# A change to a kernel

A Trainium2 kernel in raw Bass. Each change is traced through the code before it is run; then its result is given, and at the end why.

## The inputs

The reference program's inputs, by name, type and shape:

~~~text
x: float32 [3125, 256]
src: int32 [103125]
dst: int32 [103125]
edge_attr_8: float32 [103125, 8]
edge_weight: float32 [103125]
L0_gnn_Wq: float32 [256, 256]
L0_gnn_Wk: float32 [256, 256]
L0_gnn_Wv: float32 [256, 256]
L0_gnn_Wo: float32 [256, 256]
L0_ffn_router_w1: float32 [256, 128]
L0_ffn_router_b1: float32 [128]
L0_ffn_router_w2: float32 [128, 6]
L0_ffn_router_b2: float32 [6]
L0_ffn_expert_w1: float32 [6, 256, 256]
L0_ffn_expert_b1: float32 [6, 256]
L0_ffn_expert_w2: float32 [6, 256, 256]
L0_ffn_expert_b2: float32 [6, 256]
L0_ffn_expert_w3: float32 [6, 256, 256]
L0_ffn_expert_b3: float32 [6, 256]
L1_gnn_weight: float32 [256, 256]
L1_gnn_attn_l: float32 [4, 64]
L1_gnn_attn_r: float32 [4, 64]
L1_ffn_Wr: float32 [256, 8]
L1_ffn_br: float32 [8]
L1_ffn_W1: float32 [8, 256, 256]
L1_ffn_b1: float32 [8, 256]
L1_ffn_g1: float32 [8, 256]
L1_ffn_be1: float32 [8, 256]
L1_ffn_m1: float32 [8, 256]
L1_ffn_v1: float32 [8, 256]
L1_ffn_W2: float32 [8, 256, 256]
L1_ffn_b2: float32 [8, 256]
L1_ffn_g2: float32 [8, 256]
L1_ffn_be2: float32 [8, 256]
L1_ffn_m2: float32 [8, 256]
L1_ffn_v2: float32 [8, 256]
L1_ffn_Wo: float32 [8, 256, 256]
L1_ffn_bo: float32 [8, 256]
L2_gnn_W: float32 [2, 128, 256]
L2_gnn_b: float32 [2, 128]
L2_gnn_a: float32 [2, 256]
L2_ffn_weight: float32 [256, 256]
L2_ffn_bias: float32 [256]
L3_gnn_W: float32 [256, 256]
L3_gnn_b: float32 [256]
L3_ffn_gamma: float32 [256]
L3_ffn_beta: float32 [256]
L3_ffn_Wr: float32 [256, 8]
L3_ffn_br: float32 [8]
L3_ffn_W1: float32 [8, 256, 512]
L3_ffn_b1: float32 [8, 512]
L3_ffn_W2: float32 [8, 512, 256]
L3_ffn_b2: float32 [8, 256]
~~~

## The kernel

This version passes the check below. Parts that the changes do not touch are left out, as marked.

~~~python
# ... lines 1 to 6 stand in the diff
ALU = mybir.AluOpType
ACT = mybir.ActivationFunctionType
AX = mybir.AxisListType
P = 128
N = 3125
F = 256
E = 103125
TILES = -(-N // P)
NP = TILES * P
GROUP = 5
GROUPS = TILES // GROUP
# ... lines 18 to 22 left out
    def sb(self, name, shape, dt=fp32):
        return self.ctx.enter_context(self.nc.sbuf_tensor(f"{self.name}_{name}", shape, dt))
    def ps(self, name, shape, dt=fp32):
        return self.ctx.enter_context(self.nc.psum_tensor(f"{self.name}_{name}", shape, dt))
    def sem(self, name):
        self.sems.append(self.nc.alloc_semaphore(f"{self.name}_{name}"))
        return self.sems[-1]
# ... lines 30 to 32 left out
def rows(dram, g, n):
    return dram[bass.ds(g * n, n), :].rearrange("(t p) d -> p t d", p=P)
# ... lines 35 to 38 left out
def projection_phase(nc, name, ident_dram, a_dram, w_drams, out_drams, res_dram=None, bias_dram=None,
                     dots=(), beside=None, normalize=None, kept=None, rows_to=None, numbers=None, ahead=()):
# ... lines 41 to 46 left out
        ident = s.sb("ident", [P, P])
        w = s.sb("w", [P, 2, row])
        bias = s.sb("bias", [P, row]) if bias_dram is not None else None
# ... lines 50 to 52 left out
        stats = s.sb("stats", [P, GROUP, 6])
        mv = s.sb("mv", [P, GROUP, 2])
        std = s.sb("std", [P, GROUP])
        rstd = s.sb("rstd", [P, GROUP])
        epsb = s.sb("epsb", [P, 1])
        xn = [s.sb(f"xn{v}", [P, GROUP, F]) for v in range(2)]
# ... lines 59 to 62 left out
        po = [s.ps(f"po{i}", [P, 1024]) for i in range(2)]
# ... lines 64 to 72 left out
        eps_set = s.sem("eps_set")
        a_loaded = [s.sem(f"a_loaded{g}") for g in range(GROUPS)]
        res_loaded = s.sem("res_loaded")
        var_ready = s.sem("var_ready")
        std_ready = s.sem("std_ready")
        xn_ready = s.sem("xn_ready")
        turned = s.sem("turned")
        xT_ready = s.sem("xT_ready")
# ... lines 81 to 85 left out
        gather_rows, normalize_group = normalize(s, a_loaded) if normalize else (None, None)
        def tiles_of(g):
            return slice(g * GROUP, (g + 1) * GROUP)
# ... lines 89 to 138 left out
                def deviation(g):
                    if g < GROUPS and not normalize:
                        act.wait_ge(var_ready, g + 1)
                        act.activation(std[:], mv[:, :, 1], ACT.Sqrt, bias=epsb[:, 0:1]).then_inc(std_ready, 1)
# ... lines 143 to 168 left out
                def product(g, t):
                    at = g * GROUP + t
                    if at >= 2:
                        pe.wait_ge(tile_out, at - 1)
                    for n0, n1 in cuts:
                        for k in range(2):
                            last = nc.tensor.matmul(po[at % 2][:, n0:n1], xT[g % 2][:, t, k, :], w[:, k, n0:n1],
                                                    start=(k == 0), stop=(k == 1))
                    last.then_inc(product_ready, 1)
# ... lines 178 to 220 left out
                def measure(g):
                    if kept is None:
                        dve.wait_ge(a_loaded[g], 16)
                    for t in range(GROUP):
                        dve.bn_stats(stats[:, t, :], a[:, g * GROUP + t, :])
                    dve.drain()
                    for t in range(GROUP):
                        last = dve.bn_aggr(mv[:, t, :], stats[:, t, :])
                    last.then_inc(var_ready, 1)
                def scale(g):
                    if g >= 2:
                        dve.wait_ge(turned, g - 1)
                    if normalize:
                        normalize_group(dve, g, xn[g % 2], xn_ready)
                        return
                    dve.wait_ge(std_ready, g + 1)
                    dve.reciprocal(rstd[:], std[:])
                    dve.drain()
                    for t in range(GROUP):
                        last = dve.tensor_scalar(xn[g % 2][:, t, :], a[:, g * GROUP + t, :], mv[:, t, 0:1], rstd[:, t:t + 1],
                                                 ALU.subtract, ALU.mult)
                    last.then_inc(xn_ready, 1)
                def take(g, t):
                    at = g * GROUP + t
                    dve.wait_ge(product_ready, at + 1)
                    if t == 0 and g >= 2 and rows_to is None:
                        dve.wait_ge(stored[g % 2], 16 * len(out_drams) * (g // 2))
                    src, to = po[at % 2][:, 0:row], og[g % 2][:, t, :] if rows_to is None else rows_to[:, at, :]
                    if bias is None and res is not None and res_dram is not None:
                        dve.tensor_tensor(to, src, res[:, at, :], ALU.add).then_inc(tile_out, 1)
                    elif bias is None:
                        dve.tensor_copy(to, src).then_inc(tile_out, 1)
                    elif res_dram is not None:
                        dve.tensor_tensor(to, src, bias[:], ALU.add)
                        dve.drain()
                        dve.tensor_tensor(to, to, res[:, at, :], ALU.add).then_inc(tile_out, 1)
                    else:
                        dve.tensor_tensor(to, src, bias[:], ALU.add).then_inc(tile_out, 1)
                def prepare(g):
                    if not normalize:
                        measure(g)
                    scale(g)
# ... lines 263 to 283 left out
    Ex, _, H = w1.shape
    MB = H // P
    halves = [(0, 3), (3, GROUP)]
# ... lines 287 to 294 left out
        ident = s.sb("ident", [P, P])
# ... lines 296 to 304 left out
        epsb = s.sb("epsb", [P, 2])
# ... lines 306 to 311 left out
        stats = s.sb("stats", [P, GROUP, 6])
        mv = s.sb("mv", [P, GROUP, 2])
        std = s.sb("std", [P, GROUP])
        rstd = s.sb("rstd", [P, GROUP])
        xn = s.sb("xn", [P, GROUP, F])
        all_xT = s.sb("all_xT", [P, 2, NP])
# ... lines 318 to 327 left out
        pA = s.ps("pA", [P, 4, 512])
# ... lines 329 to 332 left out
        weights_loaded = [s.sem(f"weights_loaded{e}") for e in range(Ex)]
        bias_loaded = s.sem("bias_loaded")
        pool_set = s.sem("pool_set")
# ... lines 336 to 340 left out
        var_ready = s.sem("var_ready")
        std_ready = s.sem("std_ready")
        xn_ready = s.sem("xn_ready")
        turned = s.sem("turned")
        xT_ready = s.sem("xT_ready")
        logits_ready = s.sem("logits_ready")
# ... lines 347 to 360 left out
        loads = [(ident[:], ident_dram), (rw[:], router[0].rearrange("(k p) n -> p k n", p=P)), (rb[:], across(router[1], Ex))]
# ... lines 362 to 364 left out
        def tiles_of(g):
            return slice(g * GROUP, (g + 1) * GROUP)
# ... lines 367 to 399 left out
                def deviation(g):
                    act.wait_ge(var_ready, g + 1)
                    act.activation(std[:], mv[:, :, 1], ACT.Sqrt, bias=epsb[:, 0:1]).then_inc(std_ready, 1)
                def copy_turned(i):
                    act.wait_ge(turned, i + 1)
                    act.activation(all_xT[:, :, i * P:(i + 1) * P], turned_in(i).rearrange("p (k n) -> p k n", k=2),
                                   ACT.Copy).then_inc(xT_ready, 1)
                def exponentials(g):
                    act.wait_ge(shifted, g + 1)
                    act.activation(ex[:], z2[:], ACT.Exp).then_inc(exp_ready, 1)
                def hidden(g, e, layer):
                    j = HID * g + made(e, layer, 0) - MB
                    for t0, t1 in halves:
                        for m in range(MB):
                            act.wait_ge(hidden_product, j + 1)
                            act.activation((h1, h2)[layer][:, m, t0 * P:t1 * P], pA[:, j % 4, 0:(t1 - t0) * P],
                                           hidden_act[layer][0], bias=hb[layer][:, e, m:m + 1],
                                           scale=hs[layer][:, e, m:m + 1]).then_inc(hidden_ready, 1)
                            j += 1
# ... lines 419 to 640 left out
PAIR = 2 * P
REGION = NP + PAIR
SLABS = 3
# ... lines 644 to 650 stand in the diff
    KC = 2 if deep else MB
    HID = MB + 2 * deep
    BLOCKS = TILES + Ex
    routed = len(router) == 4
    cuts = [0, 5, 10, 15, 20, 23, 25] if slab else [0, 5, 10, 15, 20, 25]
    parts = list(zip(cuts, cuts[1:]))
    PARTS = len(parts)
    norms = 2 if inner_norm else 1
    exps = 2 if gate == "softmax_top2_softmax" else 1
    with ExitStack() as ctx:
# ... lines 661 to 666 stand in the diff
            wa = s.sb("wa", [P, Ex, 2, H])
# ... lines 668 to 672 left out
        ones = s.sb("ones", [P, P])
# ... lines 674 to 680 left out
        if routed:
            if not kept:
                rw1 = s.sb("rw1", [P, 2, P])
                rb1 = s.sb("rb1", [P, 1])
                rw2 = s.sb("rw2", [P, Ex])
            rh = s.sb("rh", [P, GROUP * P])
# ... lines 687 to 691 left out
        epsb = s.sb("epsb", [P, 1])
# ... lines 693 to 699 stand in the diff
        rstd = s.sb("rstd", [P, GROUP])
        all_xT = s.sb("all_xT", [P, 2, GROUP * P])
        steps = s.sb("steps", [P, Ex, Ex], i32)
        prior = s.sb("prior", [P, Ex, Ex])
# ... lines 704 to 712 left out
        region = s.sb("region", [P, Ex], i32)
        regionf = s.sb("regionf", [P, Ex])
        offset = s.sb("offset", [P, GROUP + 1, Ex])
        spot_all = s.sb("spot", [P, GROUP, Ex])
        place = s.sb("place", [P, 2, TILES])
# ... lines 718 to 724 left out
        count = s.sb("count", [P, BLOCKS + 1], i32)
        countf = s.sb("countf", [P, BLOCKS + 1])
# ... lines 727 to 735 left out
        xs = s.sb("xs", [P, 2, ROW])
# ... lines 737 to 752 left out
        pA = [s.ps(f"pA{j}", [P, 512]) for j in range(4)]
# ... lines 754 to 759 stand in the diff
        late_loaded = [s.sem(f"late_loaded{e}") for e in range(Ex)]
# ... lines 761 to 767 left out
        cells_cleared = s.sem("cells_cleared")
# ... lines 769 to 774 stand in the diff
        turned = s.sem("turned")
        xT_ready = s.sem("xT_ready")
        router_hidden = s.sem("router_hidden")
        router_act = s.sem("router_act")
        logits_ready = s.sem("logits_ready")
# ... lines 780 to 784 left out
        place_ready = s.sem("place_ready")
# ... lines 786 to 799 left out
        consts = [(ident[:], ident_dram), (earlier[:], before_dram), (rb[:], across(router[-1], Ex))]
# ... lines 801 to 805 left out
        if inner_norm:
            consts += [(gamma[:], across(inner_norm[0], F)), (beta[:], across(inner_norm[1], F))]
        weights = [(wa[:, e], w1[e].rearrange("(k p) n -> p k n", p=P)) for e in range(Ex)]
        weights += [(wb[:, e], w2[e].rearrange("(k p) n -> p k n", p=P)) for e in range(Ex)] if deep else []
# ... lines 810 to 818 stand in the diff
            return parts[i][1] - parts[i][0]
        def halves(i):
            n = size(i)
            return ((0, 3), (3, n)) if n > 3 else ((0, n),)
        HALVES = [sum(len(halves(j)) for j in range(i)) for i in range(PARTS + 1)]
        def blocks_of(eng, run, loaded=None):
            for e in range(Ex):
                if loaded:
                    eng.wait_ge(loaded[e], 16)
# ... lines 828 to 832 left out
        def clear_rows(eng, experts):
            eng.wait_ge(zero_set, 1)
            eng.wait_ge(rows_counted, 1)
            for e in experts:
                n = eng.value_load(rows_of[0:1, e:e + 1], min_val=0, max_val=NP)
                eng.dma_start(sorted_dram[bass.ds(n + e * REGION, PAIR), :].rearrange("(a p) n -> p a n", p=P),
                              zero[:].rearrange("p (a n) -> p a n", a=1).to_broadcast([P, 2, ROW])).then_inc(cleared, 16)
        def block_total(eng):
            return eng.value_load(total[0:1, 0:1], min_val=1, max_val=BLOCKS)
        with nc.Block() as block:
            @block.sync
            def _(sp):
                def store_base(g):
                    sp.dma_start(rows(out_dram, g, GROUP * P), x[:, tiles_of(g), :]).then_inc(base_stored, 16)
                def load_slab(j):
                    if j >= SLABS:
                        sp.wait_ge(slab_summed, j - SLABS + 1)
# ... lines 850 to 860 stand in the diff
                    load_slab(3)
                for to, of in weights:
                    sp.dma_start(to, of, allow_slow_non_contiguous=True).then_inc(weights_loaded, 16)
# ... lines 864 to 871 left out
                if not kept:
                    for e in range(Ex):
                        sp.dma_start(wc[:, e], w3[e].rearrange("(k p) n -> p k n", p=P)).then_inc(late_loaded[e], 16)
                if slab:
                    sp.wait_ge(base_ready, TILES)
# ... lines 877 to 883 stand in the diff
                    sp.wait_ge(pool_set, 1)
                    for late_rows in clear[1]:
                        sp.dma_start(late_rows.rearrange("(p n m) a -> p n (m a)", p=P, m=clear[0].shape[1]),
# ... lines 887 to 893 left out
                with sp.Fori(0, block_total(sp) + 1) as b:
# ... lines 895 to 897 left out
                    sp.dma_start(xs[:], sorted_dram[bass.ds(row, PAIR), :].rearrange("(a p) n -> p a n", p=P))\
# ... lines 899 to 906 stand in the diff
                    sp.wait_ge(cells_cleared, 16 * len(clear[1]))
# ... lines 908 to 913 stand in the diff
                pool.iota(steps[:], [[-1, Ex], [1, Ex]], base=0, channel_multiplier=0)
                pool.iota(region[:], [[REGION, Ex]], base=0, channel_multiplier=0)
                pool.iota(count[:], [[1, BLOCKS + 1]], base=0, channel_multiplier=0)
                pool.iota(nodes[:], [[-P, TILES]], base=NP - 1, channel_multiplier=-1)
                pool.iota(beyond[:], [[0, 1]], base=1, channel_multiplier=1, allow_small_or_imprecise_dtypes=True)
                pool.drain().then_inc(pool_set, 1)
# ... lines 920 to 942 left out
                wait_apart(scattered, 16 * 2 * TILES)
# ... lines 944 to 957 stand in the diff
                            act.wait_ge(var_ready, norms * step + i + 1)
                            act.activation(std[:, 0:n], mv[:, 0:n, 1], ACT.Sqrt, bias=epsb[:, 0:1]).then_inc(std_ready, 1)
                    if step > 0 and (not slab or step == PARTS - 2):
                        exponentials(step - 1)
                    if step < PARTS:
                        act.wait_ge(turned, step + 1)
                        if step > 0:
                            act.wait_ge(logits_ready, step)
# ... lines 966 to 979 left out
                def run(e, b):
                    for j in range(HID):
                        act.wait_ge(hidden_product, b * HID + (j + 1))
                        if j < MB:
                            to, bias = h1[:, j, :], ha[:, e, j:j + 1]
                        else:
                            to, bias = h2[:, j - MB, :], hb[:, e, j - MB:j - MB + 1]
                        act.activation(to, pA[j][:, 0:PAIR], act_1, bias=bias).then_inc(hidden_ready, 1)
                blocks_of(act, run)
            @block.tensor
# ... lines 990 to 1006 stand in the diff
                            for k in range(2):
# ... lines 1008 to 1018 stand in the diff
                            for k in range(2):
                                last = nc.tensor.matmul(logits, all_xT[:, k, t * P:(t + 1) * P], rw[:, k, :],
                                                        start=(k == 0), stop=(k == 1))
                    last.then_inc(logits_ready, 1)
                def count_group(g):
                    pe.wait_ge(best_ready, g + 1)
# ... lines 1025 to 1032 stand in the diff
                        pe.wait_ge(slab_loaded[j % SLABS], 16 * (j // SLABS))
# ... lines 1034 to 1041 left out
                if slab:
# ... lines 1043 to 1055 left out
                    count_group(PARTS - 2)
                    turn_group(PARTS - 1)
# ... lines 1058 to 1063 stand in the diff
                            turn_group(step)
                            route_group(step)
# ... lines 1066 to 1103 left out
            def _(dve):
                def norm(g):
# ... lines 1106 to 1108 left out
                    for i in range(norms):
# ... lines 1110 to 1122 left out
                        if i == 1:
                            dve.drain()
                            every = [P, n, F]
# ... lines 1126 to 1130 left out
                        last.then_inc(xn_ready, 1)
                        dve.drain()
                def choose(g):
                    mine, n = of_part(g), size(g)
                    wide, pairs = [P, n, Ex], [P, n, Ex, Ex]
                    z, z2, ex, top, both = (v[:, 0:n] for v in (z_all, z2_all, ex_all, top_all, both_all))
                    over, same, numbered = (v[:, 0:n] for v in (over_all, same_all, numbered_all))
# ... lines 1138 to 1144 stand in the diff
                        dve.tensor_reduce(top, z, AX.X, ALU.max)
                        dve.drain()
                        dve.tensor_tensor(z2, z, over_experts(top), ALU.subtract).then_inc(shifted, 1)
# ... lines 1148 to 1189 left out
                def put(g):
                    mine, n = of_part(g), size(g)
# ... lines 1192 to 1200 stand in the diff
                    if g == PARTS - 1:
# ... lines 1202 to 1213 left out
                def plan():
# ... lines 1215 to 1246 left out
                    dve.drain()
# ... lines 1248 to 1261 stand in the diff
                    dve.drain()
                    dve.scalar_tensor_tensor(x[:, j, :], value[:], 0.0, x[:, j, :], ALU.max, ALU.add)
                    dve.drain().then_inc(base_ready, 1)
                if slab:
                    dve.wait_ge(slab_bias_loaded, 16)
                    for j in range(TILES):
# ... lines 1268 to 1278 left out
                        elif j == TILES - 2:
                            choose(PARTS - 2)
                    norm(PARTS - 1)
# ... lines 1282 to 1287 stand in the diff
                            norm(step)
                        if step > 1:
# ... lines 1290 to 1293 left out
                def copy_turned(b):
                    dve.wait_ge(xs_turned, b + 2)
                    dve.tensor_copy(xT[:].rearrange("p k n -> p (k n)"), pX[:, 0:2 * PAIR]).then_inc(xs_ready, 1)
                    dve.tensor_copy(side[:], xs[:, :, F:ROW]).then_inc(xs_read, 1)
                    dve.drain()
# ... lines 1299 to 1328 left out
                if weights:
                    dve.wait_ge(weights_loaded, 16 * len(weights))
# ... lines 1331 to 1336 stand in the diff
    p = "L0_ffn_"
    Ex, _, H = a[p + "expert_w1"].shape
    x, ident, earlier = sb("x", [P, TILES, F]), sb("ident", [P, P]), sb("earlier", [P, P])
    wa, wb, wc = (sb(n, [P, Ex, 2, F]) for n in ("wa", "wb", "wc"))
    bc, ha, hb = sb("bc", [P, Ex, F]), sb("ha", [P, Ex, H // P]), sb("hb", [P, Ex, 2])
    rw1, rb1, rw2, rb = sb("rw1", [P, 2, P]), sb("rb1", [P, 1]), sb("rw2", [P, Ex]), sb("rb", [P, Ex])
    loads = [(ident[:], a["ident"]), (earlier[:], a["before"]), (rb[:], across(a[p + "router_b2"], Ex)),
             (rw1[:], a[p + "router_w1"].rearrange("(k p) n -> p k n", p=P)),
             (rb1[:], a[p + "router_b1"].rearrange("(p a) -> p a", a=1)), (rw2[:], a[p + "router_w2"])]
    loads += [(to[:, e], a[f"{p}expert_w{i}"][e].rearrange("(k p) n -> p k n", p=P))
              for i, to in ((1, wa), (2, wb), (3, wc)) for e in range(Ex)]
# ... lines 1348 to 1359 stand in the diff
                    [(ACT.Relu, *(a[p + n + str(i)] for n in ("b", "g", "be", "m", "v"))) for i in (1, 2)],
                    a[p + "W2"], a[p + "Wo"], a[p + "bo"], beside)
def ffn3(nc, a, x, slab, out, by_expert):
    p = "L3_ffn_"
    sparse_moe_phase(nc, "ffn3", a["ident"], a["before"], x, out, by_expert, (a[p + "Wr"], a[p + "br"]),
                     "top2_softmax", a[p + "W1"], ACT.Gelu, a[p + "b1"], None, None, a[p + "W2"], a[p + "b2"],
                     inner_norm=(a[p + "gamma"], a[p + "beta"]), slab=slab)
R = 8
SETS = 4
# ... lines 1369 to 1374 left out
BUCKETS = P
# ... lines 1376 to 1378 left out
STATE = MSG + HEADS
# ... lines 1380 to 1407 left out
        bias = edges[:].bitcast(fp32)[:, mine, :, 1:EDGE]
# ... lines 1409 to 1419 left out
        before = s.sb("before", [P, P])
        ones = s.sb("ones", [P, P])
# ... lines 1422 to 1450 left out
        offset = s.sb("offset", [P, BUCKETS])
# ... lines 1452 to 1460 left out
        ident = s.sb("ident", [P, P])
        w = s.sb("w", [P, 2, 3 * F])
        rows_in = [s.sb(f"rows_in{v}", [P, GROUP, F]) for v in range(2)]
        stats = s.sb("stats", [P, GROUP, 6])
        mv = s.sb("mv", [P, GROUP, 2])
        std = s.sb("std", [P, GROUP])
        rstd = s.sb("rstd", [P, GROUP])
        epsb = s.sb("epsb", [P, 1])
        xn = [s.sb(f"xn{v}", [P, GROUP, F]) for v in range(2)]
# ... lines 1470 to 1474 left out
        po = [s.ps(f"po{v}", [P, 1024]) for v in range(2)]
        ends_loaded = s.sem("ends_loaded")
        before_loaded = s.sem("before_loaded")
        pool_set = s.sem("pool_set")
# ... lines 1479 to 1484 left out
        place_ready = s.sem("place_ready")
# ... lines 1486 to 1493 left out
        var_ready = s.sem("var_ready")
        std_ready = s.sem("std_ready")
        xn_ready = s.sem("xn_ready")
        turned = s.sem("turned")
        xT_ready = s.sem("xT_ready")
# ... lines 1499 to 1504 left out
        def tiles_of(g):
            return slice(g * GROUP, (g + 1) * GROUP)
# ... lines 1507 to 1565 left out
                def copy_turned(g):
                    act.wait_ge(turned, g + 1)
                    if g >= 2:
                        act.wait_ge(product_ready, GROUP * (g - 1))
                    act.activation(xT[g % 2][:].rearrange("p t k n -> p (t k n)"), tp[:, 0:2 * GROUP * P],
                                   ACT.Copy).then_inc(xT_ready, 1)
                def take(g, t):
                    at = g * GROUP + t
                    act.wait_ge(product_ready, at + 1)
                    if t == 0 and g >= 2:
                        act.wait_ge(stored[g % 2], 32 * (g // 2))
                    to = og[g % 2][:, t, :].rearrange("p (h d) -> p h d", d=HD + 1)
                    act.activation(to[:, :, 0:HD], po[at % 2][:, 0:3 * F].rearrange("p (h d) -> p h d", d=HD),
                                   ACT.Copy).then_inc(tile_out, 1)
# ... lines 1580 to 1612 left out
                def product(g, t):
                    at = g * GROUP + t
                    if at >= 2:
                        pe.wait_ge(tile_out, at - 1)
                    for n0, n1 in ((0, 512), (512, 3 * F)):
                        for k in range(2):
                            last = nc.tensor.matmul(po[at % 2][:, n0:n1], xT[g % 2][:, t, k, :], w[:, k, n0:n1],
                                                    start=(k == 0), stop=(k == 1))
                    last.then_inc(product_ready, 1)
# ... lines 1622 to 1649 left out
                def measure(g):
                    dve.wait_ge(rows_loaded[g], 16)
                    for t in range(GROUP):
                        dve.bn_stats(stats[:, t, :], rows_in[g % 2][:, t, :])
                    dve.drain()
                    for t in range(GROUP):
                        last = dve.bn_aggr(mv[:, t, :], stats[:, t, :])
                    last.then_inc(var_ready, 1)
                def scale(g):
                    if g >= 2:
                        dve.wait_ge(turned, g - 1)
                    dve.wait_ge(std_ready, g + 1)
                    dve.reciprocal(rstd[:], std[:])
                    dve.drain()
                    for t in range(GROUP):
                        last = dve.tensor_scalar(xn[g % 2][:, t, :], rows_in[g % 2][:, t, :], mv[:, t, 0:1], rstd[:, t:t + 1],
                                                 ALU.subtract, ALU.mult)
                    last.then_inc(xn_ready, 1)
                    dve.drain()
# ... lines 1669 to 1817 left out
        ident = s.sb("ident", [P, P])
# ... lines 1819 to 1969 left out
def overflow_phase(nc, name, perm, counts, edges_dram, kv_dram, q_dram, state_dram):
    with ExitStack() as ctx:
# ... lines 1972 to 1974 left out
        state = s.sb("state", [P, STATE])
# ... lines 1976 to 1985 left out
        weight = s.sb("weight", [P, 2, HEADS])
# ... lines 1987 to 2006 left out
        with nc.Block() as block:
# ... lines 2008 to 2040 left out
            def _(dve):
# ... lines 2042 to 2045 left out
                def tile(t, n, base):
# ... lines 2047 to 2056 left out
                    with dve.Fori(0, n * R) as i:
# ... lines 2058 to 2086 left out
                        dve.tensor_tensor(sums, sums, prod[:].rearrange("p (h d) -> p h d", h=HEADS), ALU.add)
# ... lines 2088 to 2095 stand in the diff
        for k in range(TILES):
            pool.indirect_dma_start(out=raw[:, k, :], out_offset=None, in_=state_dram[0:NP, :],
                                    in_offset=rows_at(place[:, k:k + 1])).then_inc(loaded[k // GROUP], 16)
    def normalize(dve, g, to, ready):
        if g == 0:
            dve.tensor_scalar(degree[:], natural[:, :, 1], 0.0, None, ALU.is_gt)
        dve.wait_ge(loaded[g], 16 * GROUP)
# ... lines 2103 to 2121 left out
    low, high, weight = slots[:, 0], slots[:, 1], slots[:, 2]
# ... lines 2123 to 2240 left out
        ident = s.sb("ident", [P, P])
# ... lines 2242 to 2257 left out
        pool_set = s.sem("pool_set")
# ... lines 2259 to 2300 left out
                def gather_rows(k):
                    if k < TILES:
                        for to, at in ((left, left_at), (right_rows, right_at)):
                            pool.indirect_dma_start(out=to[:, k, :], out_offset=None, in_=xt_dram,
                                                    in_offset=rows_at(at[:, k:k + 1])).then_inc(neighbours_loaded, 16)
# ... lines 2306 to 2400 left out
        weight = s.sb("weight", [P, 1])
# ... lines 2402 to 2516 left out
        x_loaded = s.sem("x_loaded")
# ... lines 2518 to 2658 left out
def build_program(nc, a, out):
    def dram(name, shape, dt=fp32):
        return nc.dram_tensor(name, shape, dt, kind="Internal").ap()
    ident = a["ident"]
    order = dram("order", (NP, 4), i32)
    kv, q = dram("kv", (NP, 2 * MSG)), dram("q", (NP, MSG))
    state = dram("state", ((TILES + 1) * P, STATE))
    xs = [a["x"]] + [dram(f"x{i}", (NP, F)) for i in range(1, 6)]
    xt = dram("xt", (NP, F + 8))
    by_expert = dram("by_expert", (8 * REGION, ROW))
# ... lines 2669 to 2672 left out
    with nc.sbuf_tensor("perm", [P, ALL_TILES, 4], i32) as perm, \
            nc.sbuf_tensor("counts", [1, ALL_TILES * 2], i32) as counts, \
            nc.sbuf_tensor("main_bodies", [P, TILES], fp32) as main_bodies, \
            nc.sbuf_tensor("place", [P, TILES], i32) as place, \
            nc.sbuf_tensor("natural", [P, TILES, 2], i32) as natural:
        with nc.sbuf_tensor("edges", [P, TILES, SLOTS, EDGE], i32) as edges, \
                nc.sbuf_tensor("scratch", [P, 3, BUCKETS, TILES], fp32) as scratch, \
                nc.sbuf_tensor("first", [P, ALL_BODIES], fp32) as first, \
                nc.sbuf_tensor("piece_of", [P, ALL_BODIES], i32) as piece_of, \
                nc.sbuf_tensor("tile_of", [P, ALL_BODIES], i32) as tile_of, \
                nc.sbuf_tensor("groups", [P, 1], i32) as groups:
# ... lines 2684 to 2689 left out
        late_rows = [t[DENSE * P * NP:TILES * P * NP, :] for t in tables]
        with nc.sbuf_tensor("cell_at", [P, 2, LATE, SLOTS], i32) as cell_at, \
# ... lines 2692 to 2700 stand in the diff
                    projection_phase(nc, "xt", ident, xs[2], [a["L1_gnn_weight"]], [xt],
# ... lines 2702 to 2708 left out
        with nc.sbuf_tensor("h", [P, TILES, F + 4], fp32) as h, nc.sbuf_tensor("number", [P, 2, NP], fp32) as number:
# ... lines 2710 to 2712 left out
    with nc.sbuf_tensor("x6", [P, TILES, F], fp32) as x6, nc.sbuf_tensor("hw", [P, TILES, F], fp32) as hw, \
            nc.sbuf_tensor("slabs", [P, SLABS, TILES * P], fp32) as slabs:
# ... lines 2715 to 2761 left out
~~~

## The check

Each version is built for the chip and then run in the instruction-level simulator with its race detector on. The run must end, and the outputs must be finite and agree with the reference within bounds. A version can fail by a data race, a semaphore race, a deadlock, NaN or inf, wrong values, a read of memory that it has not written, or a refusal by the build. The simulator fills memory that was never written with NaN and refuses most reads of bytes that still belong to an earlier tile.

## Change 1, to the kernel above

~~~diff
--- before.py
+++ after.py
@@ -1,6 +1,7 @@
 import concourse.bass as bass
 from concourse import mybir
 from contextlib import ExitStack
+from dataclasses import dataclass
 fp32 = mybir.dt.float32
 i32 = mybir.dt.int32
 bf16 = mybir.dt.bfloat16
@@ -644,7 +645,7 @@
 ROW = F + 4
 TARGET_ROW, CHOICE, AHEAD, SHARE = F, F + 1, F + 2, F + 3
 def sparse_moe_phase(nc, name, ident_dram, before_dram, x_dram, out_dram, sorted_dram, router, gate, w1, act_1, b1,
-                     w2, b2, w3, b3, inner_norm=None, slab=None, clear=None, kept=None):
+                     w2, b2, w3, b3, inner_norm=None, slab=None, clear=None, kept=None, project=None):
     Ex, _, H = w1.shape
     MB = H // P
     deep = w2 is not None
@@ -661,6 +662,10 @@
         s = Scope(nc, ctx, name)
         if kept:
             x, ident, earlier, wa, wb, wc, bc, ha, hb, rw1, rb1, rw2, rb = kept
+            raw = s.sb("raw", [P, TILES, STATE])
+            ow = s.sb("ow", [P, 2, F])
+            oxn = [s.sb(f"oxn{v}", [P, GROUP, F]) for v in range(2)]
+            oxT = [s.sb(f"oxT{v}", [P, GROUP, 2, P]) for v in range(2)]
         else:
             ident = s.sb("ident", [P, P])
             earlier = s.sb("earlier", [P, P])
@@ -693,7 +698,10 @@
         zero = s.sb("zero", [P, ROW])
         if not slab and not kept:
             x = s.sb("x", [P, TILES, F])
-        xn = s.sb("xn", [P, TILES, ROW])
+        if kept:
+            xn = raw[:].rearrange("p t d -> p (t d)")[:, 0:TILES * ROW].rearrange("p (t d) -> p t d", d=ROW)
+        else:
+            xn = s.sb("xn", [P, TILES, ROW])
         stats = s.sb("stats", [P, GROUP, 6])
         mv = s.sb("mv", [P, GROUP, 2])
         std = s.sb("std", [P, GROUP])
@@ -754,6 +762,13 @@
         pX = s.ps("pX", [P, 3 * 512])
         pS = s.ps("pS", [P, 512])
         x_loaded = [s.sem(f"x_loaded{g}") for g in range(GROUPS)]
+        projection_loaded = s.sem("projection_loaded")
+        raw_loaded = [s.sem(f"raw_loaded{g}") for g in range(GROUPS)]
+        oxn_ready = s.sem("oxn_ready")
+        oxn_turned = s.sem("oxn_turned")
+        oxT_ready = s.sem("oxT_ready")
+        projected = s.sem("projected")
+        x_ready = s.sem("x_ready")
         const_loaded = s.sem("const_loaded")
         weights_loaded = s.sem("weights_loaded")
         weights_used = s.sem("weights_used")
@@ -769,6 +784,7 @@
         all_added = s.sem("all_added")
         xs_read = s.sem("xs_read")
         pool_set = s.sem("pool_set")
+        eps_set = s.sem("eps_set")
         var_ready = s.sem("var_ready")
         std_ready = s.sem("std_ready")
         xn_ready = s.sem("xn_ready")
@@ -810,9 +826,17 @@
         weights += [(bc[:].rearrange("p e f -> p (e f)"), across(b3.rearrange("e f -> (e f)"), Ex * F))]
         weights += [(ha[:], b1)] + ([(hb[:], b2)] if deep else [])
         if kept:
-            consts, weights = [], []
+            consts, weights = project.loads[:6], project.loads[6:]
+            gather_rows, normalize_rows = project.rows(s, raw, raw_loaded)
+            po = [pA[3][:, 0:F], pS[:, 0:F]]
         def tiles_of(g):
             return slice(g * GROUP, (g + 1) * GROUP)
+        def logits_of(g):
+            at = g % 2 * 64 if kept else 0
+            return (pA[2] if kept else pA[2 + g % 2])[:, at:at + size(g) * Ex]
+        def counts_of(g, every):
+            at = 128 + every * 128 if kept else every * 256
+            return (pA[2] if kept else pS)[:, at:at + size(g) * Ex]
         def of_part(i):
             return slice(*parts[i])
         def size(i):
@@ -850,11 +874,14 @@
                     sp.dma_start(slabs[:, j % SLABS, :], weight_slabs[j, :, :]).then_inc(slab_loaded[j % SLABS], 16)
                 if slab:
                     sp.dma_start(slab_bc[:], across(slab_bias, F)).then_inc(slab_bias_loaded, 16)
-                elif not kept:
+                elif kept:
+                    sp.dma_start(x[:, tiles_of(0), :], rows(x_dram, 0, GROUP * P)).then_inc(x_loaded[0], 16)
+                    sp.dma_start(ow[:], project.weight.rearrange("(k p) n -> p k n", p=P)).then_inc(projection_loaded, 16)
+                else:
                     sp.dma_start(x[:, tiles_of(0), :], rows(x_dram, 0, GROUP * P)).then_inc(x_loaded[0], 16)
                 for to, of in consts:
                     sp.dma_start(to, of, allow_slow_non_contiguous=True).then_inc(const_loaded, 16)
-                if not slab and not kept:
+                if not slab:
                     for g in range(1, GROUPS):
                         sp.dma_start(x[:, tiles_of(g), :], rows(x_dram, g, GROUP * P)).then_inc(x_loaded[g], 16)
                 if slab:
@@ -877,7 +904,9 @@
                     store_base(GROUPS - 1)
                 else:
                     for g in range(GROUPS):
-                        if not kept:
+                        if kept:
+                            sp.wait_ge(x_ready, GROUP * (g + 1))
+                        else:
                             sp.wait_ge(x_loaded[g], 16)
                         store_base(g)
                 if clear:
@@ -899,8 +928,8 @@
                         .then_inc(xs_loaded, 16)
                 sp.wait_ge(base_stored, 16 * GROUPS)
                 sp.wait_ge(all_added, 1)
+                sp.wait_ge(weights_loaded, 16 * len(weights))
                 if not kept:
-                    sp.wait_ge(weights_loaded, 16 * len(weights))
                     for e in range(Ex):
                         sp.wait_ge(late_loaded[e], 16)
                 if clear:
@@ -908,6 +937,9 @@
             @block.gpsimd
             def _(pool):
                 pool.memset(epsb[:], EPS)
+                if kept:
+                    pool.drain().then_inc(eps_set, 1)
+                    gather_rows(pool)
                 pool.memset(ones[:], 1.0)
                 if clear:
                     pool.memset(clear[0][:], 0.0)
@@ -944,14 +976,50 @@
                 pool.sem_inc(all_added, 1)
             @block.scalar
             def _(act):
-                act.wait_ge(pool_set, 1)
+                if not kept:
+                    act.wait_ge(pool_set, 1)
                 if consts:
                     act.wait_ge(const_loaded, 16 * len(consts))
+                if kept:
+                    act.wait_ge(eps_set, 1)
                 def exponentials(g):
                     for i in range(exps):
                         act.wait_ge(shifted, exps * g + i + 1)
                         act.activation(ex_all[:, 0:size(g)], z2_all[:, 0:size(g)], ACT.Exp).then_inc(exp_ready, 1)
-                for step in range(PARTS + 1):
+                def copy_projected(g):
+                    act.wait_ge(oxn_turned, g + 1)
+                    if g >= 2:
+                        act.wait_ge(projected, GROUP * (g - 1))
+                    act.activation(oxT[g % 2][:].rearrange("p t k n -> p (t k n)"), pX[:, 0:2 * GROUP * P],
+                                   ACT.Copy).then_inc(oxT_ready, 1)
+                def deviation(g):
+                    act.wait_ge(var_ready, g + 1)
+                    act.activation(std[:], mv[:, :, 1], ACT.Sqrt, bias=epsb[:, 0:1]).then_inc(std_ready, 1)
+                def copy_turned(g):
+                    act.wait_ge(turned, g + 1)
+                    if g > 0:
+                        act.wait_ge(logits_ready, g)
+                    act.activation(all_xT[:].rearrange("p k (t n) -> p t k n", n=P),
+                                   pX[:, 0:2 * GROUP * P].rearrange("p (t k n) -> p t k n", k=2, n=P),
+                                   ACT.Copy).then_inc(xT_ready, 1)
+                def hidden(g):
+                    for i, (t0, t1) in enumerate(halves(g)):
+                        act.wait_ge(router_hidden, HALVES[g] + i + 1)
+                        act.activation(rh[:, t0 * P:t1 * P], pA[i][:, 0:(t1 - t0) * P], ACT.Relu,
+                                       bias=rb1[:, 0:1]).then_inc(router_act, 1)
+                if kept:
+                    copy_projected(0)
+                    for g in range(GROUPS + 1):
+                        if g > 0:
+                            copy_turned(g - 1)
+                            hidden(g - 1)
+                        if g + 1 < GROUPS:
+                            copy_projected(g + 1)
+                        if g < GROUPS:
+                            deviation(g)
+                        if g > 0:
+                            exponentials(g - 1)
+                for step in range(0 if kept else PARTS + 1):
                     if step < PARTS:
                         n = size(step)
                         for i in range(norms):
@@ -990,17 +1058,20 @@
             def _(pe):
                 if not slab and consts:
                     pe.wait_ge(const_loaded, 16 * len(consts))
-                pe.wait_ge(pool_set, 1)
+                if not kept:
+                    pe.wait_ge(pool_set, 1)
                 def turn_group(g):
                     pe.wait_ge(xn_ready, norms * g + norms)
-                    if g > 0:
+                    if kept:
+                        pe.wait_ge(oxT_ready, min(g + 2, GROUPS))
+                    elif g > 0:
                         pe.wait_ge(xT_ready, g)
                     for t in range(size(g)):
                         for k in range(2):
                             c = (t * 2 + k) * P
                             last = nc.tensor.transpose(pX[:, c:c + P], xn[:, parts[g][0] + t, k * P:(k + 1) * P], ident[:])
                     last.then_inc(turned, 1)
-                def route_group(g):
+                def hide_group(g):
                     pe.wait_ge(xT_ready, g + 1)
                     if routed:
                         for i, (t0, t1) in enumerate(halves(g)):
@@ -1008,11 +1079,17 @@
                                 last = nc.tensor.matmul(pA[i][:, 0:(t1 - t0) * P], rw1[:, k, :],
                                                         all_xT[:, k, t0 * P:t1 * P], start=(k == 0), stop=(k == 1))
                             last.then_inc(router_hidden, 1)
+                def route_group(g):
+                    if not kept:
+                        hide_group(g)
+                    if routed:
                         pe.wait_ge(router_act, HALVES[g + 1])
-                    if g > 1:
+                    if kept and g > 0:
+                        pe.wait_ge(place_ready, g)
+                    elif g > 1:
                         pe.wait_ge(logits_read, g - 1)
                     for t in range(size(g)):
-                        logits = pA[2 + g % 2][:, t * Ex:(t + 1) * Ex]
+                        logits = logits_of(g)[:, t * Ex:(t + 1) * Ex]
                         if routed:
                             last = nc.tensor.matmul(logits, rh[:, t * P:(t + 1) * P], rw2[:], start=True, stop=True)
                         else:
@@ -1025,8 +1102,8 @@
                     if g > 0:
                         pe.wait_ge(place_ready, g)
                     pairs = both[:, 0:size(g), :].rearrange("p t e -> p (t e)")
-                    nc.tensor.matmul(pS[:, 0:size(g) * Ex], earlier[:], pairs, start=True, stop=True)
-                    nc.tensor.matmul(pS[:, 256:256 + size(g) * Ex], ones[:], pairs, start=True, stop=True)\
+                    nc.tensor.matmul(counts_of(g, 0), earlier[:], pairs, start=True, stop=True)
+                    nc.tensor.matmul(counts_of(g, 1), ones[:], pairs, start=True, stop=True)\
                         .then_inc(prefix_ready, 1)
                 def sum_slab(j, between=None):
                     if j >= SLABS:
@@ -1058,6 +1135,49 @@
                     route_group(PARTS - 1)
                     count_group(PARTS - 1)
                     pe.wait_ge(value_ready, TILES)
+                elif kept:
+                    def turn_projected(g):
+                        pe.wait_ge(oxn_ready, g + 1)
+                        if g > 0:
+                            pe.wait_ge(oxT_ready, g)
+                        if g > 1:
+                            pe.wait_ge(xT_ready, g - 1)
+                        for t in range(GROUP):
+                            for k in range(2):
+                                c = (t * 2 + k) * P
+                                last = nc.tensor.transpose(pX[:, c:c + P], oxn[g % 2][:, t, k * P:(k + 1) * P], ident[:])
+                        last.then_inc(oxn_turned, 1)
+                    def product(g, t):
+                        at = g * GROUP + t
+                        if t == 0:
+                            pe.wait_ge(oxT_ready, g + 1)
+                        if at >= 2:
+                            pe.wait_ge(x_ready, at - 1)
+                        for k in range(2):
+                            last = nc.tensor.matmul(po[at % 2], oxT[g % 2][:, t, k, :], ow[:, k, :], start=(k == 0), stop=(k == 1))
+                        last.then_inc(projected, 1)
+                    pe.wait_ge(projection_loaded, 16)
+                    turn_projected(0)
+                    for g in range(GROUPS + 1):
+                        if g < GROUPS:
+                            product(g, 0)
+                            product(g, 1)
+                        if g > 0:
+                            turn_group(g - 1)
+                        if g < GROUPS:
+                            product(g, 2)
+                        if g > 0:
+                            hide_group(g - 1)
+                        if g < GROUPS:
+                            product(g, 3)
+                            product(g, 4)
+                        if g + 1 < GROUPS:
+                            turn_projected(g + 1)
+                        if g > 0:
+                            route_group(g - 1)
+                            if g == 1:
+                                pe.wait_ge(pool_set, 1)
+                            count_group(g - 1)
                 else:
                     for step in range(PARTS + 1):
                         if step < PARTS:
@@ -1138,7 +1258,7 @@
                     def over_experts(v):
                         return v.rearrange("p (t a) -> p t a", a=1).to_broadcast(wide)
                     dve.wait_ge(logits_ready, g + 1)
-                    dve.tensor_tensor(z, pA[2 + g % 2][:, 0:n * Ex].rearrange("p (t e) -> p t e", e=Ex),
+                    dve.tensor_tensor(z, logits_of(g).rearrange("p (t e) -> p t e", e=Ex),
                                       rb[:].rearrange("p (a e) -> p a e", a=1).to_broadcast(wide), ALU.add).then_inc(logits_read, 1)
                     dve.drain()
                     for i in range(exps):
@@ -1192,9 +1312,9 @@
                     spot = spot_all[:, 0:n]
                     dve.wait_ge(prefix_ready, g + 1)
                     for t in range(n):
-                        dve.tensor_tensor(offset[:, t + 1, :], offset[:, t, :], pS[:, 256 + t * Ex:256 + (t + 1) * Ex], ALU.add)
-                        dve.drain()
-                    dve.tensor_tensor(spot, offset[:, 0:n, :], pS[:, 0:n * Ex].rearrange("p (t e) -> p t e", e=Ex),
+                        dve.tensor_tensor(offset[:, t + 1, :], offset[:, t, :], counts_of(g, 1)[:, t * Ex:(t + 1) * Ex], ALU.add)
+                        dve.drain()
+                    dve.tensor_tensor(spot, offset[:, 0:n, :], counts_of(g, 0).rearrange("p (t e) -> p t e", e=Ex),
                                       ALU.add)
                     dve.drain()
                     dve.tensor_copy(offset[:, 0, :], offset[:, n, :])
@@ -1248,14 +1368,17 @@
                     dve.tensor_copy(row_of[:], used[:])
                     dve.drain().then_inc(plan_ready, 1)
                 dve.memset(zero[:], 0.0).then_inc(zero_set, 1)
+                def set_constants():
+                    dve.wait_ge(pool_set, 1)
+                    dve.tensor_scalar(prior[:], steps[:], 0.0, None, ALU.is_lt)
+                    dve.tensor_copy(regionf[:], region[:])
+                    dve.tensor_copy(countf[:], count[:])
+                    dve.tensor_copy(offset[:, 0, :], region[:])
+                    dve.drain()
                 if consts:
                     dve.wait_ge(const_loaded, 16 * len(consts))
-                dve.wait_ge(pool_set, 1)
-                dve.tensor_scalar(prior[:], steps[:], 0.0, None, ALU.is_lt)
-                dve.tensor_copy(regionf[:], region[:])
-                dve.tensor_copy(countf[:], count[:])
-                dve.tensor_copy(offset[:, 0, :], region[:])
-                dve.drain()
+                if not kept:
+                    set_constants()
                 def take_slab(j):
                     dve.wait_ge(slab_summed, j + 1)
                     dve.tensor_tensor(value[:], pA[j % 2][:, 0:F], slab_bc[:], ALU.add).then_inc(value_ready, 1)
@@ -1282,6 +1405,48 @@
                     put(PARTS - 2)
                     choose(PARTS - 1)
                     put(PARTS - 1)
+                elif kept:
+                    def prepare(g):
+                        if g >= 2:
+                            dve.wait_ge(oxn_turned, g - 1)
+                        normalize_rows(dve, g, oxn[g % 2], oxn_ready)
+                    def take(g, t):
+                        at = g * GROUP + t
+                        dve.wait_ge(projected, at + 1)
+                        dve.tensor_tensor(x[:, at, :], po[at % 2], x[:, at, :], ALU.add).then_inc(x_ready, 1)
+                    def measure(g, t):
+                        dve.bn_stats(stats[:, t, :], x[:, g * GROUP + t, :])
+                    def scale(g):
+                        dve.wait_ge(std_ready, g + 1)
+                        dve.reciprocal(rstd[:], std[:])
+                        dve.drain()
+                        for t in range(GROUP):
+                            last = dve.tensor_scalar(xn[:, g * GROUP + t, 0:F], x[:, g * GROUP + t, :], mv[:, t, 0:1],
+                                                     rstd[:, t:t + 1], ALU.subtract, ALU.mult)
+                        last.then_inc(xn_ready, 1)
+                        dve.drain()
+                    prepare(0)
+                    prepare(1)
+                    for g in range(GROUPS + 1):
+                        if g < GROUPS:
+                            dve.wait_ge(x_loaded[g], 16)
+                            for t in range(GROUP):
+                                take(g, t)
+                                dve.drain()
+                                measure(g, t)
+                            if g + 2 < GROUPS:
+                                prepare(g + 2)
+                            dve.drain()
+                            for t in range(GROUP):
+                                last = dve.bn_aggr(mv[:, t, :], stats[:, t, :])
+                            last.then_inc(var_ready, 1)
+                        if g == 1:
+                            set_constants()
+                        if g > 0:
+                            choose(g - 1)
+                            put(g - 1)
+                        if g < GROUPS:
+                            scale(g)
                 else:
                     for step in range(PARTS + 2):
                         if step < PARTS:
@@ -1331,6 +1496,11 @@
                 copy_turned(0)
                 blocks_of(dve, run)
                 share_out(block_total(dve))
+@dataclass
+class Projection:
+    loads: list
+    weight: object
+    rows: object
 def first_experts(nc, a, ctx):
     def sb(name, shape):
         return ctx.enter_context(nc.sbuf_tensor(f"ffn0_{name}", shape, fp32))
@@ -1348,12 +1518,12 @@
     loads += [(bc[:].rearrange("p e f -> p (e f)"), across(a[p + "expert_b3"].rearrange("e f -> (e f)"), Ex * F)),
               (ha[:], a[p + "expert_b1"]), (hb[:], a[p + "expert_b2"])]
     return (x, ident, earlier, wa, wb, wc[:], bc, ha, hb, rw1, rb1, rw2, rb), loads
-def ffn0(nc, a, kept, out, by_expert, clear):
+def ffn0(nc, a, project, kept, x, out, by_expert, clear):
     p = "L0_ffn_"
-    sparse_moe_phase(nc, "ffn0", a["ident"], a["before"], None, out, by_expert[0:6 * REGION, :],
+    sparse_moe_phase(nc, "ffn0", a["ident"], a["before"], x, out, by_expert[0:6 * REGION, :],
                      (a[p + "router_w1"], a[p + "router_b1"], a[p + "router_w2"], a[p + "router_b2"]),
                      "softmax_top2_softmax", a[p + "expert_w1"], ACT.Relu, a[p + "expert_b1"],
-                     a[p + "expert_w2"], a[p + "expert_b2"], a[p + "expert_w3"], a[p + "expert_b3"], clear=clear, kept=kept)
+                     a[p + "expert_w2"], a[p + "expert_b2"], a[p + "expert_w3"], a[p + "expert_b3"], clear=clear, kept=kept, project=project)
 def ffn1(nc, a, left, right, x, out, beside):
     p = "L1_ffn_"
     dense_moe_phase(nc, "ffn1", a["ident"], left, right, x, out, (a[p + "Wr"], a[p + "br"]), a[p + "W1"],
@@ -2088,8 +2258,7 @@
                         dve.drain()
                     dve.drain().then_inc(tile_done, 1)
                 slots(dve, tile)
-def own_rows(nc, s, loaded, state_dram, place, natural):
-    raw = s.sb("raw", [P, TILES, STATE])
+def own_rows(nc, s, raw, loaded, state_dram, place, natural):
     degree = s.sb("degree", [P, TILES])
     inv = s.sb("inv", [P, GROUP, HEADS])
     def gather(pool):
@@ -2692,9 +2861,9 @@
                 nc.sbuf_tensor("cell_of", [P, 2, LATE, SLOTS], fp32) as cell_of:
             with nc.sbuf_tensor("zeros", [P, 640], fp32) as zeros, ExitStack() as early:
                 kept, loads = first_experts(nc, a, early)
-                projection_phase(nc, "wo", ident, None, [a["L0_gnn_Wo"]], [], res_dram=xs[0], rows_to=kept[0], ahead=loads,
-                                 normalize=lambda s, loaded: own_rows(nc, s, loaded, state, place, natural))
-                ffn0(nc, a, kept, xs[2], by_expert, (zeros, late_rows))
+                project = Projection(loads, a["L0_gnn_Wo"],
+                                     lambda s, raw, loaded: own_rows(nc, s, raw, loaded, state, place, natural))
+                ffn0(nc, a, project, kept, xs[0], xs[2], by_expert, (zeros, late_rows))
             with nc.sbuf_tensor("left", [P, TILES, F + 8], fp32) as left, \
                     nc.sbuf_tensor("right", [P, TILES, F + 8], fp32) as right:
                 with nc.sbuf_tensor("slots", [P, 3, SLOT_TILES, SLOTS], fp32) as slots:
~~~

### Trace

1. The diff, in its order.
- Import and `Projection` dataclass: host code only.
- Signature: adds `project`. The kept branch allocates `raw`, `ow`, `oxn[2]`, `oxT[2]`; `xn` becomes a view of the first `TILES*ROW` elements of each partition of `raw`.
- Twelve semaphore slots (`projection_loaded`, five `raw_loaded`, `oxn_ready`, `oxn_turned`, `oxT_ready`, `projected`, `x_ready`, `eps_set`).
- `consts`/`weights` come from `project.loads`; `po` is `pA[3]` and `pS`; `logits_of`, `counts_of` move into `pA[2]`.
- SP: loads x and `ow`, stores after `x_ready`, always waits on `weights_loaded`.
- Pool: `eps_set`, then the gathers. ACT, PE, DVE: new kept schedules; `pool_set` waits move.
- `own_rows` takes `raw`; the `wo` projection phase is removed and merged into `ffn0`.

2. Loads. `loads` starts with ident, earlier, rb, rw1, rb1, rw2, so `[:6]` is exactly the constants. The other 18 + 3 = 21 are weights. PE, ACT and DVE wait 96 on `const_loaded` before ident or rb1 is used, and PE waits `projection_loaded` 16 before `ow`. DVE has `if weights: dve.wait_ge(weights_loaded, 16 * len(weights))`, now active with 336, and SP waits on it at the end. The PE and ACT weight waits are in omitted lines; nothing printed shows them missing. `wc` is among the 21, so the late semaphores are not needed.

3. Does `xn` overwrite raw rows not yet consumed? ROW is 260. Heads are written as `HD + 1` over 3F columns, so MSG is 256 + HEADS and STATE is 256 + 2*HEADS, at least 260 for two heads or more. `xn` group g covers elements 1300g to 1300(g+1); raw group g+1 starts at 5*STATE*(g+1), not below that. So `scale(g)` touches only raw groups 0..g. DVE has run `prepare` through min(g+2, 4) by then, each behind `dve.wait_ge(loaded[g], 16 * GROUP)`, with a drain in between. Neither the gather DMA nor a normalize read can meet it.

4. PSUM total: pA 4 banks, pX 3, pS 1, all eight, unchanged. SBUF growth: raw replaces `xn` (a few KiB at most), ow 2048, oxn 10240, oxT 10240, about 24 KiB. The full total cannot be formed, since several sizes are omitted.

5. First trips, PE. `turn_projected(0)` needs `oxn_ready` 1 from `prepare(0)`. ACT `copy_projected(0)` gives `oxT_ready` 1. Products 0 and 1 go to pA[3] and pS; product 2 waits `x_ready` 1, so take 0 has read pA[3]. Product 4 waits 3. `turn_projected(1)` needs `oxn_ready` 2 and `oxT_ready` 1, so pX has been read. DVE `take`s five, runs `prepare(2)` behind `oxn_turned` 1, gives `var_ready` 1. ACT runs `copy_projected(1)`, then `deviation(0)`; DVE `scale(0)` gives `xn_ready` 1.

6. g = 1. Products 5 and 6 wait `x_ready` 4 and 5. `turn_group(0)` wants `xn_ready` 1 and `oxT_ready` 2: both met. Product 7 wants `x_ready` 6, `hide_group(0)` wants `xT_ready` 1 from `copy_turned(0)`, products 8 and 9 follow the takes. `turn_projected(2)` wants `oxn_ready` 3 (given in DVE trip 0) and `xT_ready` 1. `route_group(0)` wants `router_act` 2 from `hidden(0)`. Meanwhile ACT goes to `copy_projected(2)` (`oxn_turned` 3, `projected` 5), then `deviation(1)`, whose `var_ready` 2 DVE gives before `choose(0)`. Then `exponentials(0)` answers `choose(0)`. Does `deviation(1)` overwrite std too early? `scale(0)` precedes the `bn_aggr` that gives `var_ready` 2. It does not.

7. A middle trip, g = 3. PE products 15..19 need `oxT_ready` 4, from ACT trip 2. `turn_group(2)` needs `xn_ready` 3, given at the end of DVE trip 2. ACT `copy_turned(2)` needs `logits_ready` 2, from PE trip 2. `turn_projected(4)` needs `oxn_ready` 5 (`prepare(4)`, DVE trip 2), `oxT_ready` 4 and `xT_ready` 3. `route_group(2)` waits `place_ready` 2, given by `put(1)`. No cycle.

8. Last trip, g = 5. `turn_group(4)` waits `oxT_ready` `min(6, 5)` = 5. The preceding pX user is then `turn_group(3)`, not a projection turn: is its reader waited for? `hide_group(3)` waited `xT_ready` 4 earlier on PE. Ordered. ACT finishes with copy_turned, hidden and exponentials of 4; DVE with choose and put of 4.

9. Bank sharing in pA[2]. The Trainium skill's PSUM page makes PE writing one bank and quadrant while DVE reads it an error, even at other columns. Logits of g are written only after `place_ready` g, so counts of g-1 have been read; counts of g are written after `best_ready` g+1, which follows the logits read in `choose`. The line `pe.wait_ge(place_ready, g)` in `count_group` served the same purpose for pS. A `start` matmul here also clears the whole bank's bits, but routed logits and counts are single matmuls with `start=True, stop=True`, so no open group is lost. Columns 0..29, 64..93, 128..157 and 256..285 do not overlap. pA[0] and pA[1] are reused after `router_act` of the earlier group.

10. Later use of pA[3] by the expert blocks: PE has waited `xn_ready` 5, which follows all 25 takes on DVE. Closed.

11. SBUF reuse. `oxT[g % 2]` waits `projected` 5(g-1), both readers of that buffer being finished. `oxn[g % 2]` waits `oxn_turned` g-1. `all_xT` and `rh` are rewritten by ACT after `logits_ready` g, when both hide and route matmuls have ended. `mv` and `stats` are rewritten by DVE only after the earlier scale; DVE drains between `take` and `measure`, and before `bn_aggr`.

12. x and the store. Each take waits `x_loaded[g]` 16; `store_base(g)` waits `x_ready` 5(g+1). `rows(x_dram, 4, 640)` reaches row 3199; the row count of `a["x"]` is not printed, but the other entries of `xs` have NP rows. This stays open.

13. Pool constants. epsb is drained into `eps_set`, which ACT waits on. ones is read by PE first in `count_group(0)`, after `pool_set`. DVE runs `set_constants` before `choose(0)`, hence before `put` reads `offset`. SP waits for `pool_set` after the stores, and no store depends on SP's later work. No circle.

14. Operands. The take has one PSUM input and one SBUF input; offset adds likewise; GpSimd touches no PSUM. The ACT copies keep matching shapes `[P, 5, 2, 128]`.

15. Weighing. The riskiest new access is `xn` laid over `raw`, closed by `prepare(g + 2)` coming before `scale(g)` and by ROW not exceeding STATE; next is pA[2], closed by `pe.wait_ge(place_ready, g)`. What is left open lies in omitted lines: the PE/ACT weight waits, padding of x, space. No printed line gives a fault, so the forecast is a pass.

Verdict before the run: it passes the check (chance of passing: 80 in 100).

### Result

The version passed the check.

## Why change 1 passed

A near version failed with a data race:

~~~text
RaceCondition: Single-core race (core 0)
READ(ffn0_x) without proper synchronization with prior op WRITE(ffn0_x) which is DVE instruction #934, but this READ is only synchronized with DVE instructions through #933.
Prior Instruction I-3973 : DVE TensorTensor wait:S[ffn0_projected]>=1 out=[dt.float32@ffn0_x_set:[[6400, 128], [1, 256]]] in=[dt.float32@ffn0_pA3_set:[[512, 128], [1, 256]], dt.float32@ffn0_x_set:[[6400, 128], [1, 256]]] op=AluOpType.add  update:S[ffn0_x_ready]++1
Current Instruction I-3976 : DVE BNStats out=[dt.float32@ffn0_stats_set:[[30, 128], [1, 6]]] in=[dt.float32@ffn0_x_set:[[6400, 128], [1, 256]]] 
~~~

From that version to this one:

~~~diff
--- before.py
+++ after.py
@@ -1433,8 +1433,6 @@
                             for t in range(GROUP):
                                 take(g, t)
-                                if t > 0:
-                                    measure(g, t - 1)
-                            dve.drain()
-                            measure(g, GROUP - 1)
+                                dve.drain()
+                                measure(g, t)
                             if g + 2 < GROUPS:
                                 prepare(g + 2)
~~~

The easiest place to break is the new DVE loop. `take(g, t)` writes `x[:, at, :]` with a `tensor_tensor`, and `measure(g, t)` then reads the same tile with `bn_stats`. Between them stands `dve.drain()`, and a second drain stands before `bn_aggr`.

The near version had no drain inside that loop. It ran `measure(g, t - 1)` straight after `take(g, t)` and drained only before the last tile. Its message names the write I-3973, a TensorTensor waiting for `ffn0_projected` >= 1, which is `take(0, 0)`. The read is the BNStats I-3976, likely `measure(0, 0)` after `take(0, 1)`. The read was synchronized only through DVE instruction #933, while the write is #934. So one DVE op in between did not satisfy the checker.

The rule, from the message, is that a DVE read of a DVE write must be synchronized past that write. The vector page says the pipeline DRAIN does not make such a read safe, but in its measured cases one intervening DVE op removed the stale read. That is milder than the message; the near version on a chip is not run.

Elsewhere, `prepare(g + 2)` precedes `scale(g)`, which keeps `xn` off unread `raw` rows, and `pe.wait_ge(place_ready, g)` guards `pA[2]`.

The trace in hindsight. The forecast was right. Step 11 decided the near version's point: "DVE drains between `take` and `measure`". Steps 3, 9 and 15 closed the two other main risks.

Two details are false. In step 11, for `oxT[g % 2]`, "both readers of that buffer being finished". The readers are the five products of group g-2, ten matmuls; the count 5(g-1) does cover them. In step 14, only `copy_turned` has the shape `[P, 5, 2, 128]`; `copy_projected` copies a flat `[P, 1280]` on both sides, which still match.

Step 3 rested on an inferred STATE, step 9 on the left-out increments of `place_ready` and `best_ready`, and step 2 on left-out weight waits. The pass settles for the simulator the doubts over space, the rows of `a["x"]` and those waits.

To carry over. When a merge puts a producer and its consumer on one DVE queue, check that a drain, or a semaphore wait that synchronizes DVE past that write, stands after each write and before its read; the checker did not accept an interleaved op in its place.
